# Pacing of the indirect gathers and scatters on the GpSimd queue in the GNN kernel

A Trainium2 kernel in raw Bass, reviewed for correctness before it was run.

## The reference

~~~python
import numpy as np
import jax
import jax.numpy as jnp
def _softmax(x, axis=-1):
    return jax.nn.softmax(x, axis=axis)
def _gelu(x):
    return jax.nn.gelu(x, approximate=True)
def _silu(x):
    return jax.nn.silu(x)
def _sigmoid(x):
    return jax.nn.sigmoid(x)
def _layernorm(x, axis=-1, eps=1e-05):
    m = jnp.mean(x, axis=axis, keepdims=True)
    v = jnp.var(x, axis=axis, keepdims=True)
    return (x - m) / jnp.sqrt(v + eps)
def _scatter_add(tgt, idx, src, axis=0):
    return tgt.at[idx].add(src)
def _segment_sum(src, seg, n):
    return jax.ops.segment_sum(src, seg, n)
kernel_name = 'mk_gnn_resnorm_d2_gnn_r64_44184e'
def setup_inputs(seed: int=0):
    np.random.seed(seed)
    _w = jnp.asarray
    def _rec_inputs():
        import jax
        import jax.numpy as jnp
        _gk = jax.random.key(seed)
        x = -0.000202 + 1 * jax.random.normal(jax.random.fold_in(_gk, 1), (100000, 128), jnp.float32)
        src = jax.random.randint(jax.random.fold_in(_gk, 2), (25000,), 0, 100000, jnp.int32)
        dst = jnp.minimum((100000 * jax.random.uniform(jax.random.fold_in(_gk, 3), (25000,)) ** 2.0).astype(jnp.int32), 99999)
        _o = jnp.argsort(dst, stable=True)
        src = src[_o]
        dst = dst[_o]
        return (x, src, dst)
    x, src, dst = _rec_inputs()
    def _L0_gnn_setup():
        import jax, jax.numpy as jnp
        import numpy as np
        N_NODES = 50000
        N_EDGES = 9375
        D_IN = 128
        D_OUT = 128
        key = jax.random.key(seed)
        k1, k2, k3, k4 = jax.random.split(key, 4)
        x = jax.random.normal(k1, (N_NODES, D_IN), dtype=jnp.float32)
        edge_index = jax.random.randint(k2, (2, N_EDGES), 0, N_NODES, dtype=jnp.int64)
        W1 = jax.random.normal(k3, (2 * D_IN, D_OUT), dtype=jnp.float32) * (1.0 / np.sqrt(2 * D_IN))
        b1 = jnp.zeros((D_OUT,), dtype=jnp.float32)
        W2 = jax.random.normal(k4, (D_OUT, D_OUT), dtype=jnp.float32) * (1.0 / np.sqrt(D_OUT))
        b2 = jnp.zeros((D_OUT,), dtype=jnp.float32)
        return {'x': x, 'edge_index': edge_index, 'W1': W1, 'b1': b1, 'W2': W2, 'b2': b2}
    _L0_gnn_all = _L0_gnn_setup()
    _L0_gnn_in = {k: v for k, v in _L0_gnn_all.items() if k in ('W1', 'b1', 'W2', 'b2')}
    del _L0_gnn_all
    def _L1_gnn_setup():
        import jax, jax.numpy as jnp
        import numpy as np
        N_NODES = 50000
        N_EDGES = 12500
        D_IN = 128
        D_OUT = 128
        key = jax.random.key(seed)
        ks = jax.random.split(key, 8)
        x = jax.random.normal(ks[0], (N_NODES, D_IN), dtype=jnp.float32)
        edge_index = jax.random.randint(ks[1], (2, N_EDGES), 0, N_NODES, dtype=jnp.int64)
        s = 1.0 / np.sqrt(D_IN)
        so = 1.0 / np.sqrt(D_OUT)
        W1 = jax.random.uniform(ks[2], (D_IN, D_OUT), jnp.float32, -s, s)
        b1 = jax.random.uniform(ks[3], (D_OUT,), jnp.float32, -s, s)
        W2 = jax.random.uniform(ks[4], (D_OUT, D_OUT), jnp.float32, -so, so)
        b2 = jax.random.uniform(ks[5], (D_OUT,), jnp.float32, -so, so)
        Wres = jax.random.uniform(ks[6], (D_IN, D_OUT), jnp.float32, -s, s)
        bres = jax.random.uniform(ks[7], (D_OUT,), jnp.float32, -s, s)
        return {'x': x, 'edge_index': edge_index, 'W1': W1, 'b1': b1, 'W2': W2, 'b2': b2, 'Wres': Wres, 'bres': bres}
    _L1_gnn_all = _L1_gnn_setup()
    _L1_gnn_in = {k: v for k, v in _L1_gnn_all.items() if k in ('W1', 'b1', 'W2', 'b2', 'Wres', 'bres')}
    del _L1_gnn_all
    return {'x': x, 'src': src, 'dst': dst, 'L0_gnn_W1': _L0_gnn_in['W1'], 'L0_gnn_b1': _L0_gnn_in['b1'], 'L0_gnn_W2': _L0_gnn_in['W2'], 'L0_gnn_b2': _L0_gnn_in['b2'], 'L1_gnn_W1': _L1_gnn_in['W1'], 'L1_gnn_b1': _L1_gnn_in['b1'], 'L1_gnn_W2': _L1_gnn_in['W2'], 'L1_gnn_b2': _L1_gnn_in['b2'], 'L1_gnn_Wres': _L1_gnn_in['Wres'], 'L1_gnn_bres': _L1_gnn_in['bres']}
def reference(x, src, dst, L0_gnn_W1, L0_gnn_b1, L0_gnn_W2, L0_gnn_b2, L1_gnn_W1, L1_gnn_b1, L1_gnn_W2, L1_gnn_b2, L1_gnn_Wres, L1_gnn_bres):
    import jax
    import jax.numpy as jnp
    def _L0_gnn_ref(x, edge_index, W1, b1, W2, b2):
        import jax, jax.numpy as jnp
        import numpy as np
        N_NODES = 50000
        N_EDGES = 9375
        D_IN = 128
        D_OUT = 128
        row, col = (edge_index[0], edge_index[1])
        x_col = x[col]
        feat = jnp.concatenate([x_col, x[row] - x_col], axis=-1)
        h = jax.nn.relu(feat @ W1 + b1)
        messages = h @ W2 + b2
        out = jax.ops.segment_max(messages, col, num_segments=x.shape[0])
        out = jnp.where(jnp.isneginf(out), jnp.zeros_like(out), out)
        return out
    def _L1_gnn_ref(x, edge_index, W1, b1, W2, b2, Wres, bres):
        import jax, jax.numpy as jnp
        import numpy as np
        N_NODES = 50000
        N_EDGES = 12500
        D_IN = 128
        D_OUT = 128
        src = edge_index[0]
        dst = edge_index[1]
        agg = jax.ops.segment_sum(x[src], dst, num_segments=x.shape[0])
        h = x + agg
        h = jnp.maximum(h @ W1 + b1, 0.0) @ W2 + b2
        res = x @ Wres + bres
        return res + h
    edge_index = jnp.stack([src, dst])
    x = _layernorm(x + _L0_gnn_ref(x, edge_index, L0_gnn_W1, L0_gnn_b1, L0_gnn_W2, L0_gnn_b2), axis=-1)
    x = _layernorm(x + _L1_gnn_ref(x, edge_index, L1_gnn_W1, L1_gnn_b1, L1_gnn_W2, L1_gnn_b2, L1_gnn_Wres, L1_gnn_bres), axis=-1)
    return x
_drawn_inputs = setup_inputs
def setup_inputs(seed=0):
    import zlib
    import numpy as np
    out = dict(_drawn_inputs(seed))
    spreads = {'L0_gnn_b1': (0.0, 0.32), 'L0_gnn_b2': (0.0, 0.1)}
    factors = {'L1_gnn_b1': 3.307}
    for name, (base, spread) in spreads.items():
        noise = np.random.default_rng([zlib.crc32(name.encode()), seed]).standard_normal(out[name].shape)
        drawn = base * np.exp(spread * noise) if base else spread * noise
        out[name] = jnp.asarray(drawn.astype(out[name].dtype))
    for name, factor in factors.items():
        out[name] = (out[name] * factor).astype(out[name].dtype)
    return out
~~~

## The kernel before

This version passed the check below.

Parts that the change does not touch are left out, as marked.

~~~python
from contextlib import ExitStack
import concourse.bass as bass
from concourse import mybir
FP32 = mybir.dt.float32
BF16 = mybir.dt.bfloat16
FP16 = mybir.dt.float16
I32 = mybir.dt.int32
ALU = mybir.AluOpType
ACT = mybir.ActivationFunctionType
AX = mybir.AxisListType
P = 128
EPS = 1e-5
TILES = 4
ROWS = TILES * P
SLOTS = 4
BIG = 1 << 21
LOWEST = -3.0e38
PART = 512
def gnn_program(nc, x, src, dst, e_w1, e_b1, e_w2, e_b2, w1, b1, w2, b2, wres, bres, out):
    N, D = x.shape
    E = src.shape[0]
    UNITS = -(-N // ROWS)
    BODIES = UNITS // SLOTS
    assert UNITS == BODIES * SLOTS and N % 32 == 0
    GROUPS = -(-E // ROWS)
    OF_PARITY = [len(range(q, GROUPS, 2)) for q in range(2)]
    ETILES = GROUPS * TILES
    FULL = E // P
    REST = E - FULL * P
    STEPS = GROUPS + 3
    HEAD = 8
    FIRST_A = HEAD + STEPS
    BORDER = FIRST_A + GROUPS // 2
    FIRST_B = BORDER + SLOTS
    FIRST_C = FIRST_B + STEPS
    SRC_FIRST = GROUPS - 7
    LAST = BODIES - 1
    assert FIRST_C + SLOTS < UNITS and D == P and N <= PART * PART
    ctx = ExitStack()
    with ctx:
        def sb(name, shape, dt=FP32):
            return ctx.enter_context(nc.sbuf_tensor(name, shape, dt))
        def ps(name):
            return ctx.enter_context(nc.psum_tensor(name, [P, ROWS], FP32))
        def sem(name):
            return ctx.enter_context(nc.semaphore(name))
        def sems(name, n):
            return [sem(f"{name}{i}") for i in range(n)]
        x1e_table = nc.dram_tensor("x1e_table", [2 * GROUPS * ROWS, D], FP32, kind="Internal").ap()
        x1eT_spill = nc.dram_tensor("x1eT_spill", [P, GROUPS * ROWS], FP32, kind="Internal").ap()
        src_dram = nc.dram_tensor("src_dram", [ETILES, P], FP32, kind="Internal").ap()
        mask_dram = nc.dram_tensor("mask_dram", [2, ETILES, P], BF16, kind="Internal").ap()
        ident = sb("ident", [P, P])
        center = sb("center", [P, P])
        raw = sb("raw", [P, 6, P])
        W1A, W1B, EW2, W1R, W2R, RES = range(6)
        wd = sb("wd", [P, P])
        wc1 = sb("wc1", [P, P])
        wc2 = sb("wc2", [P, P])
        wcr = sb("wcr", [P, P])
        wtmp = sb("wtmp", [P, 3, P])
        bias_cols = sb("bias_cols", [P, 3])
        brow = sb("brow", [P, 3, P])
        bsum = sb("bsum", [P, 2])
        eps_col = sb("eps_col", [P, 1])
        shared = sb("shared", [P, 6, ROWS])
        index_rows = shared[:, :, :].rearrange("p n d -> p (n d)")[:, 0:20 * P]
        index_rows = index_rows.rearrange("p (a n h e) -> p a n h e", a=2, n=5, h=2)
        idx_in = index_rows[:, 0].bitcast(I32)
        idx_f = index_rows[:, 1]
        same = sb("same", [P, 2, P])
        mask_rows = sb("mask_rows", [P, 2, 2, P], BF16)
        idx = sb("idx", [P, 4, 2 * P], I32)
        WHOLE = E // ROWS
        assert WHOLE % SLOTS == 0
        last_dst = sb("last_dst", [1, WHOLE], I32)
        stores_16 = sb("stores_16", [1, WHOLE], I32)
        x_in = sb("x_in", [P, SLOTS, ROWS])
        x1 = sb("x1", [P, 2, ROWS])
        xT = sb("xT", [P, SLOTS, ROWS])
        hT = sb("hT", [P, 2, ROWS])
        o_rows = sb("o_rows", [P, SLOTS, ROWS])
        bn_a = sb("bn_a", [P, 2, TILES, 6])
        mv = sb("mv", [P, SLOTS, 3 * TILES, 2])
        sd = sb("sd", [P, SLOTS, 3 * TILES])
        rs = sb("rs", [P, SLOTS, 3 * TILES])
        junk = sb("junk", [P, 2, ROWS])
        edge_rows = sb("edge_rows", [P, ETILES * P])
        xd_rows = sb("xd_rows", [P, SLOTS, ROWS])
        xsT = sb("xsT", [P, 2, ROWS])
        xdT = sb("xdT", [P, 2, ROWS])
        ehT = sb("ehT", [P, 2, ROWS])
        x1eT = sb("x1eT", [P, 2, ROWS])
        scanT, zT, x1e_rows = shared[:, 0:2, :], shared[:, 2:4, :], shared[:, 4:6, :]
        mask = sb("mask", [P, 2, ROWS], BF16)
        bn_z = sb("bn_z", [P, TILES, 6])
        bn_x = sb("bn_x", [P, 2, TILES, 6])
        mv_e = sb("mv_e", [P, 2, 2 * TILES, 2])
        sd_e = sb("sd_e", [P, 2, 2 * TILES])
        rs_e = sb("rs_e", [P, 2, 2 * TILES])
        zsT_sum = scanT
        sumT = xsT
        eh2T = ehT
        src_bc = sb("src_bc", [P, SLOTS, ROWS])
        steps = shared[:, 2:6, :].bitcast(FP16).rearrange("p n (h d) -> p n h d", h=2)
        match = sb("match", [P, 2, ROWS], FP16)
        deltas = sb("deltas", [P, 2, 2, P], FP16)
        first = sb("first", [P, 2])
        place_w = sb("place_w", [P, 4], FP16)
        row_number = sb("row_number", [P, 1], I32)
        src_value, valid = ehT[:, 0, 0:2 * P], ehT[:, 0, 2 * P:4 * P]
        int_parts = ehT[:, 1, :].bitcast(I32).rearrange("p (a n) -> p a n", a=2)
        parts = x1eT[:, 0, :].rearrange("p (a n) -> p a n", a=2)
        parts_above = x1eT[:, 1, :].rearrange("p (a n) -> p a n", a=2)
        places = shared[:, 0, 0:2 * ETILES].rearrange("p (n c) -> p n c", c=2)
        own_row, to_match = shared[:, 1, 0:ETILES], shared[:, 1, ETILES:2 * ETILES]
        psT = ps("psT")
        psH = ps("psH")
        psY = [ps("psY0"), ps("psY1")]
        psE = [ps(f"psE{i}") for i in range(4)]
        s_w = sem("weights_loaded")
        s_i = sem("indices_loaded")
        s_is = sem("src_indices_loaded")
        s_iz = sem("index_pads_written")
        s_last = sem("last_dst_loaded")
        s_c = sem("constants_built")
        s_turn = sem("scatter_turn")
        s_c2 = sem("center_built")
        s_dv = sem("setup_vector_steps")
        s_pe = sem("setup_tensor_steps")
        s_mst = sem("masks_stored")
        s_srcst = sem("src_values_stored")
        s_above = sem("parts_above_loaded")
        s_deltas = sem("deltas_built")
        s_place = sem("places_ready")
        s_rown = sem("row_numbers_written")
        s_paused = sem("pauses_taken")
        s_issued = sem("descriptors_written")
        s_own = sem("own_rows_written")
        src_loaded = sems("src_loaded", SLOTS)
        steps_done = sem("steps_done")
        cand_done = sem("cand_done")
        match_done = sem("match_done")
        pos_done = sem("pos_done")
        places_done = sem("places_done")
        x_loaded = sems("x_loaded", SLOTS)
        stored = sems("stored", SLOTS)
        bn1_done = sem("bn1_done")
        var1_done = sem("var1_done")
        x1_done = sem("x1_done")
        t_done = sem("t_done")
        xT_done = sem("xT_done")
        w1_done = sem("w1_done")
        hT_done = sem("hT_done")
        y_done = sem("y_done")
        var2_done = sem("var2_done")
        std_done = sem("std_done")
        rstd_done = sem("rstd_done")
        o_done = sem("o_done")
        src_gathered = sems("src_gathered", SLOTS)
        dst_gathered = sems("dst_gathered", SLOTS)
        mask_loaded = sems("mask_loaded", 2)
        tx_done = sem("tx_done")
        xsT_done = sem("xsT_done")
        xdT_done = sem("xdT_done")
        eh_done = sem("eh_done")
        ehT_done = sem("ehT_done")
        m_done = sem("m_done")
        max_done = sem("max_done")
        zT_done = sem("zT_done")
        bt_done = sem("bt_done")
        bnz_done = sem("bnz_done")
        bnx_done = sem("bnx_done")
        vare_done = sem("vare_done")
        stde_done = sem("stde_done")
        rstde_done = sem("rstde_done")
        x1e_done = sem("x1e_done")
        scaled_done = sem("scaled_done")
        xt_done = sem("xt_done")
        x1eT_done = sem("x1eT_done")
        spilled = sems("spilled", 2)
        tabled = sems("tabled", 2)
        own_tabled = sems("own_tabled", 2)
        z_gathered = sems("z_gathered", SLOTS)
        maskb_loaded = sems("maskb_loaded", 2)
        x1eT_loaded = sems("x1eT_loaded", 2)
        zt_done = sem("zt_done")
        sum_done = sem("sum_done")
        hsum_done = sem("hsum_done")
        we_done = sem("we_done")
        eh2_done = sem("eh2_done")
        ye_done = sem("ye_done")
        vary_done = sem("vary_done")
        res_done = sem("res_done")
        final = sems("final", SLOTS)
        SRC_IDX_STEP = 2
        WEIGHT_STEPS = SRC_IDX_STEP + 7
        SRC_STEP = WEIGHT_STEPS + 2
        SCAT_STEP = WEIGHT_STEPS + 4
        MASK_STEP = WEIGHT_STEPS + 6
        IDX_STEP = WEIGHT_STEPS + 7
        PARTS_STEP = IDX_STEP + 4
        SETUP_STEPS = PARTS_STEP + 1
        BODY_SHIFT = (SLOTS * ROWS).bit_length() - 1
        assert SLOTS * ROWS == 1 << BODY_SHIFT
        HALF = P * P
        A_ROWS, B_ROWS, Y_ROWS = slice(0, TILES), slice(TILES, 2 * TILES), slice(2 * TILES, 3 * TILES)
        def is_unit(n):
            return 0 <= n < UNITS
        def is_group(g):
            return 0 <= g < GROUPS
        def wait(eng, s, n):
            if n > 0:
                eng.wait_ge(s, n)
        def tiles(ap):
            return ap.rearrange("p (t d) -> p t d", t=TILES)
        def cut(t):
            return slice(t * P, (t + 1) * P)
        def group_rows(g):
            return edge_rows[:, g * ROWS:(g + 1) * ROWS]
        def joint(s):
            return slice(0 if s >= 2 else TILES, 2 * TILES if s <= GROUPS else TILES)
        def is_joint(s):
            return 1 <= s <= GROUPS + 1
        def roots_of(n, y=False):
            first = 0 if is_unit(n + 2) else TILES
            last = 3 * TILES if y else 2 * TILES if is_unit(n - 3) else TILES
            return slice(first, last)
        def walk(head, dense, lead_s, step_s, lead_a, step_a, lead_b, step_b, lead_b_early=False):
            for n in range(HEAD):
                head(n)
            lead_s()
            for s in range(STEPS):
                step_s(s, HEAD + s)
            lead_a()
            for s in range(STEPS):
                step_a(s, FIRST_A + s // 2 if s // 2 < BORDER - FIRST_A else None, s % 2)
            if lead_b_early:
                lead_b()
            for n in range(BORDER, FIRST_B):
                dense(n)
            if not lead_b_early:
                lead_b()
            for s in range(STEPS):
                step_b(s, FIRST_B + s)
            for n in range(FIRST_C, UNITS + 3):
                dense(n)
        block = ctx.enter_context(nc.Block(no_gpsimd_drain=True))
        @block.sync
        def _(sp):
            def rows_of(a, n):
                base = min(n * ROWS, N - ROWS)
                return a[base:base + ROWS, :].rearrange("(p r) d -> p (r d)", p=P)
            def load(n):
                if is_unit(n):
                    wait(sp, x1_done, n - SLOTS + 1)
                    sp.dma_start(x_in[:, n % SLOTS, :], rows_of(x, n)).then_inc(x_loaded[n % SLOTS], 16)
            def store(n):
                if is_unit(n):
                    wait(sp, o_done, n + 1)
                    if n == UNITS - 1:
                        sp.wait_ge(stored[(n - 1) % SLOTS], 16 * ((n - 1) // SLOTS + 1))
                    sp.dma_start(rows_of(out, n), o_rows[:, n % SLOTS, :]).then_inc(stored[n % SLOTS], 16)
            def dense(n):
                load(n + SLOTS)
                store(n - 4)
                if n == UNITS + 2:
                    store(n - 3)
            def store_sources():
                sp.wait_ge(s_dv, SRC_STEP)
                for h in range(2):
                    rows = P if h == 0 else ETILES - P
                    sp.dma_start(src_dram[h * P:h * P + rows, :], src_value[0:rows, cut(h)]).then_inc(s_srcst, 16)
            def store_masks():
                sp.wait_ge(s_dv, MASK_STEP)
                for m in range(2):
                    for h in range(2):
                        rows = P if h == 0 else ETILES - P
                        sp.dma_start(mask_dram[m, h * P:h * P + rows, :], mask_rows[0:rows, m, h, :]).then_inc(s_mst, 16)
            def load_parts_above():
                sp.wait_ge(s_dv, PARTS_STEP)
                sp.dma_start(parts_above[1:P, :, :], parts[0:P - 1, :, :]).then_inc(s_above, 16)
                sp.dma_start(parts_above[0:1, :, P:2 * P], parts[P - 1:P, :, 0:P]).then_inc(s_above, 16)
            def head(n):
                dense(n)
                if n == 2:
                    store_sources()
                if n == 4:
                    store_masks()
                if n == 5:
                    load_parts_above()
            def feed_s(g):
                if is_group(g):
                    wait(sp, match_done, g - 3)
                    sp.dma_start(src_bc[:, g % SLOTS, :], src_dram.rearrange("t e -> (t e)")[g * ROWS:(g + 1) * ROWS]
                                 .unsqueeze(0).broadcast_to([P, ROWS])).then_inc(src_loaded[g % SLOTS], 16)
            def lead_s():
                sp.wait_ge(s_srcst, 32)
                feed_s(0)
                feed_s(1)
            def step_s(s, n):
                dense(n)
                feed_s(s + 2)
            def load_mask(g):
                if is_group(g):
                    wait(sp, max_done, g - 1)
                    sp.dma_start(mask[:, g % 2, :], mask_dram[0].rearrange("t e -> (t e)")[g * ROWS:(g + 1) * ROWS]
                                 .unsqueeze(0).broadcast_to([P, ROWS])).then_inc(mask_loaded[g % 2], 16)
            def store_x1e(g):
                if is_group(g):
                    wait(sp, x1e_done, g + 1)
                    sp.dma_start(x1e_table[g * ROWS:(g + 1) * ROWS, :].rearrange("(t p) d -> p t d", p=P),
                                 tiles(x1e_rows[:, g % 2, :])).then_inc(tabled[g % 2], 16)
            def store_own(g):
                if is_group(g):
                    at = (GROUPS + g) * ROWS
                    wait(sp, scaled_done, g + 1)
                    sp.dma_start(x1e_table[at:at + ROWS, :].rearrange("(t p) d -> p t d", p=P),
                                 tiles(group_rows(g))).then_inc(own_tabled[g % 2], 16)
            def spill(g):
                if is_group(g):
                    wait(sp, x1eT_done, g + 1)
                    sp.dma_start(x1eT_spill[:, g * ROWS:(g + 1) * ROWS], x1eT[:, g % 2, :]).then_inc(spilled[g % 2], 16)
            def lead_a():
                sp.wait_ge(match_done, GROUPS)
                sp.wait_ge(s_mst, 64)
                load_mask(0)
            def step_a(s, n, h):
                if n is not None and h == 0:
                    dense(n)
                spill(s - 3)
                store_own(s - 2)
                store_x1e(s - 2)
                load_mask(s + 1)
            def feed_b(g):
                if is_group(g):
                    wait(sp, sum_done, g - 1)
                    sp.dma_start(mask[:, g % 2, :], mask_dram[1].rearrange("t e -> (t e)")[g * ROWS:(g + 1) * ROWS]
                                 .unsqueeze(0).broadcast_to([P, ROWS])).then_inc(maskb_loaded[g % 2], 16)
                    wait(sp, ye_done, g - 1)
                    sp.dma_start(x1eT[:, g % 2, :], x1eT_spill[:, g * ROWS:(g + 1) * ROWS]).then_inc(x1eT_loaded[g % 2], 16)
            def lead_b():
                for q in range(2):
                    sp.wait_ge(spilled[q], 16 * OF_PARITY[q])
                sp.wait_ge(max_done, GROUPS)
                feed_b(0)
            def step_b(s, n):
                dense(n)
                feed_b(s + 1)
            def load_indices(n, a, done):
                sp.dma_start(idx_in[:, n, 0, :], a[0:HALF].rearrange("(j p) -> j p", p=P)).then_inc(done, 16)
                sp.dma_start(idx_in[0:FULL - P, n, 1, :],
                             a[HALF:FULL * P].rearrange("(j p) -> j p", p=P)).then_inc(done, 16)
                sp.dma_start(idx_in[FULL - P:FULL - P + 1, n, 1, 0:REST],
                             a[FULL * P:E].rearrange("(j p) -> j p", j=1)).then_inc(done, 16)
            sp.wait_ge(s_iz, 1)
            load_indices(0, src, s_is)
            load(0)
            load(1)
            sp.wait_ge(s_iz, 2)
            for n in (1, 2):
                load_indices(n, dst, s_i)
            sp.dma_start(idx_in[:, 3, 0, :], dst[1:HALF + 1].rearrange("(j p) -> j p", p=P)).then_inc(s_i, 16)
            sp.dma_start(idx_in[0:FULL - P, 3, 1, :],
                         dst[HALF + 1:FULL * P + 1].rearrange("(j p) -> j p", p=P)).then_inc(s_i, 16)
            sp.dma_start(idx_in[FULL - P:FULL - P + 1, 3, 1, 0:REST - 1],
                         dst[FULL * P + 1:E].rearrange("(j p) -> j p", j=1)).then_inc(s_i, 16)
            load(2)
            load(3)
            sp.dma_start(idx_in[0:1, 4, 0, 1:P], dst[0:P - 1].rearrange("(j p) -> j p", j=1)).then_inc(s_i, 16)
            sp.dma_start(idx_in[1:P, 4, 0, :], dst[P - 1:HALF - 1].rearrange("(j p) -> j p", p=P)).then_inc(s_i, 16)
            sp.dma_start(idx_in[0:FULL - P, 4, 1, :],
                         dst[HALF - 1:FULL * P - 1].rearrange("(j p) -> j p", p=P)).then_inc(s_i, 16)
            sp.dma_start(idx_in[FULL - P:FULL - P + 1, 4, 1, 0:REST],
                         dst[FULL * P - 1:E - 1].rearrange("(j p) -> j p", j=1)).then_inc(s_i, 16)
            sp.dma_start(last_dst[0:1, :], dst[0:WHOLE * ROWS].rearrange("(o g e) -> o g e", o=1, e=ROWS)[:, :, ROWS - 1],
                         allow_slow_non_contiguous=True).then_inc(s_last, 16)
            walk(head, dense, lead_s, step_s, lead_a, step_a, lead_b, step_b, lead_b_early=True)
            for k in range(SLOTS):
                sp.wait_ge(stored[k], 16 * BODIES)
        @block.gpsimd
        def _(pool):
            nc.gpsimd.memset(idx_in[:, 0, :, :], 0).then_inc(s_iz, 1)
            nc.gpsimd.memset(ident[:, :], 0.0)
            nc.gpsimd.memset(center[:, :], -1.0 / P).then_inc(s_c2, 1)
            nc.gpsimd.memset(idx_in[:, 1, :, :], 0)
            nc.gpsimd.memset(idx_in[:, 2, :, :], BIG)
            nc.gpsimd.memset(idx_in[:, 3:5, :, :], -1).then_inc(s_iz, 1)
            pool.wait_ge(s_c2, 1)
            nc.gpsimd.affine_select(out=ident[:, :], in_=ident[:, :], compare_op=ALU.not_equal, fill=1.0,
                                    base=0, pattern=[[-1, P]], channel_multiplier=1)
            nc.gpsimd.affine_select(out=center[:, :], in_=center[:, :], compare_op=ALU.not_equal, fill=1.0 - 1.0 / P,
                                    base=0, pattern=[[-1, P]], channel_multiplier=1).then_inc(s_c, 1)
            nc.gpsimd.iota(row_number[:, :], pattern=[[0, 1]], base=0, channel_multiplier=1).then_inc(s_rown, 1)
            nc.gpsimd.iota(idx[:, 3, 0:ETILES], pattern=[[P, ETILES]], base=GROUPS * ROWS,
                           channel_multiplier=1).then_inc(s_own, 1)
            pool.wait_ge(s_dv, SRC_IDX_STEP)
            SRC, DST, SCAT, PLACE = range(4)
            issued = [0]
            limit = pool.alloc_register("last_row")
            pool.reg_mov(limit, N - 1)
            def pace(kw):
                issued[0] += 1
                if issued[0] % 2 == 0:
                    kw["engine_sem"] = s_issued
            def issued_pair():
                if issued[0] % 2 == 0:
                    pool.wait_ge(s_issued, issued[0] // 2)
                    pool.nop().then_inc(s_paused, 1)
            def gather(to, table, what, t, done):
                kw = {}
                pace(kw)
                nc.gpsimd.indirect_dma_start(to, None, table, bass.IndirectOffsetOnAxis(idx[:, what, t:t + 1], 0),
                                             **kw).then_inc(done, 16)
                issued_pair()
            def scatter(table, frm, t, done):
                kw = {}
                pace(kw)
                nc.gpsimd.indirect_dma_start(table, bass.IndirectOffsetOnAxis(idx[:, SCAT, t:t + 1], 0), frm, None,
                                             bounds_check=limit, oob_is_err=False, **kw).then_inc(done, 16)
                issued_pair()
            def gather_src(g):
                j, r = divmod(g, SLOTS)
                wait(pool, src_gathered[r], 16 * TILES * j)
                for t in range(TILES):
                    gather(edge_rows[:, cut(g * TILES + t)], x, SRC, g * TILES + t, src_gathered[r])
            def gather_dst(g):
                j, r = divmod(g, SLOTS)
                wait(pool, dst_gathered[r], 16 * TILES * j)
                wait(pool, tx_done, g - SLOTS + 1)
                for t in range(TILES):
                    gather(xd_rows[:, r, cut(t)], x, DST, g * TILES + t, dst_gathered[r])
            for g in range(SRC_FIRST):
                gather_src(g)
                if g == GROUPS // 2:
                    pool.wait_ge(s_dv, IDX_STEP)
                    for d in range(SLOTS):
                        gather_dst(d)
            late = SRC_FIRST
            for g in range(SLOTS, GROUPS):
                gather_dst(g)
                if g % 4 == 0 and late < GROUPS:
                    gather_src(late)
                    late += 1
            assert late == GROUPS
            for q in range(2):
                pool.wait_ge(tabled[q], 16 * OF_PARITY[q])
                pool.wait_ge(own_tabled[q], 16 * OF_PARITY[q])
            pool.wait_ge(s_place, 4)
            for g in range(GROUPS):
                j, r = divmod(g, SLOTS)
                wait(pool, z_gathered[r], 16 * TILES * j)
                for t in range(TILES):
                    gather(edge_rows[:, cut(g * TILES + t)], x1e_table, PLACE, g * TILES + t, z_gathered[r])
            def stores_needed(g):
                top = g + SLOTS - 1
                earlier = pool.value_load(stores_16[0:1, top:top + 1], min_val=0, max_val=16 * LAST)
                return pool.snap(earlier + 16)
            pool.wait_ge(s_dv, SETUP_STEPS)
            count = stores_needed(0)
            for g in range(GROUPS):
                j, r = divmod(g, SLOTS)
                wait(pool, final[r], 16 * TILES * j)
                pool.wait_ge(res_done, g + 1)
                if g < WHOLE and r == 0:
                    for k in range(SLOTS):
                        pool.wait_ge(stored[k], count)
                    pool.nop().then_inc(s_turn, 1)
                elif g == WHOLE:
                    for k in range(SLOTS):
                        pool.wait_ge(stored[k], 16 * BODIES)
                for t in range(TILES):
                    if t == TILES - 1 and r == SLOTS - 1 and g + 1 < WHOLE:
                        count = stores_needed(g + 1)
                    scatter(out, edge_rows[:, cut(g * TILES + t)], g * TILES + t, final[r])
            for r in range(SLOTS):
                pool.wait_ge(final[r], 16 * TILES * len(range(r, GROUPS, SLOTS)))
        @block.vector
        def _(dve):
            v = nc.vector
            step = [0]
            def link(ins):
                step[0] += 1
                ins.then_inc(s_dv, 1)
                dve.wait_ge(s_dv, step[0])
            def stats(bn, rows, done):
                for t in range(TILES):
                    last = v.bn_stats(bn[:, t, :], rows[:, cut(t)])
                last.then_inc(done, 1)
            def center_scale(to, rows, mv, rs, done):
                for t in range(TILES):
                    last = v.tensor_scalar(to[:, cut(t)], rows[:, cut(t)], mv[:, t, 0:1], rs[:, t:t + 1],
                                           ALU.subtract, ALU.mult)
                last.then_inc(done, 1)
            def norm1_stats(n):
                if is_unit(n):
                    dve.wait_ge(x_loaded[n % SLOTS], 16 * (n // SLOTS + 1))
                    stats(bn_a[:, n % 2, :, :], x_in[:, n % SLOTS, :], bn1_done)
            def norm1_var(n):
                if is_unit(n):
                    dve.wait_ge(bn1_done, n + 1)
                    for t in range(TILES):
                        last = v.bn_aggr(mv[:, (n - 2) % SLOTS, t, :], bn_a[:, n % 2, t, :])
                    last.then_inc(var1_done, 1)
            def recip(n, y=False):
                part = roots_of(n, y)
                dve.wait_ge(std_done, n + 3)
                v.reciprocal(rs[:, n % SLOTS, part], sd[:, n % SLOTS, part]).then_inc(rstd_done, 1)
            def norm1_scale(n):
                if is_unit(n):
                    slot = (n - 2) % SLOTS
                    dve.wait_ge(rstd_done, n + 1)
                    wait(dve, t_done, n - 1)
                    center_scale(x1[:, n % 2, :], x_in[:, n % SLOTS, :], mv[:, slot, A_ROWS, :], rs[:, slot, A_ROWS],
                                 x1_done)
            def finish(n):
                if is_unit(n):
                    slot = (n + 3) % SLOTS
                    dve.wait_ge(rstd_done, n + 6)
                    if n == FIRST_B - 3:
                        dve.wait_ge(o_done, n)
                    wait(dve, stored[n % SLOTS], 16 * (n // SLOTS))
                    v.tensor_tensor(tiles(o_rows[:, n % SLOTS, :]), tiles(psY[n % 2][:, :]),
                                    rs[:, slot, B_ROWS].unsqueeze(2).broadcast_to([P, TILES, P]),
                                    ALU.mult).then_inc(o_done, 1)
            def dense(n):
                norm1_scale(n + 1)
                norm1_var(n + 2)
                norm1_stats(n + 3)
                recip(n)
                if n >= FIRST_B:
                    finish(n - 3)
            def compare(g):
                if is_group(g):
                    r = g % SLOTS
                    dve.wait_ge(src_loaded[r], 16 * (g // SLOTS + 1))
                    wait(dve, pos_done, g - SLOTS + 1)
                    v.tensor_scalar(steps[:, r, 0, :], src_bc[:, r, :], first[:, 0:1], None, ALU.is_ge)
                    v.tensor_scalar(steps[:, r, 1, :], src_bc[:, r, :], first[:, 1:2], None,
                                    ALU.is_ge).then_inc(steps_done, 1)
            def find(g):
                if is_group(g):
                    q = g % 2
                    dve.wait_ge(cand_done, g + 1)
                    wait(dve, pos_done, g - 1)
                    v.tensor_tensor(match[:, q, :], psE[q][:, :], src_bc[:, g % SLOTS, :],
                                    ALU.is_equal).then_inc(match_done, 1)
            def keep_places(g):
                if is_group(g):
                    dve.wait_ge(pos_done, g + 1)
                    v.tensor_copy(places[:, g * TILES:(g + 1) * TILES, :],
                                  psE[2 + g % 2][:, 0:2 * TILES]
                                  .rearrange("p (n c) -> p n c", c=2)).then_inc(places_done, 1)
            def lead_s():
                dve.wait_ge(s_above, 32)
                v.tensor_tensor(deltas[:, :, :, :].rearrange("p a h j -> p a (h j)"), parts, parts_above,
                                ALU.subtract).then_inc(s_deltas, 1)
            def step_s(s, n):
                compare(s)
                norm1_scale(n + 1)
                find(s - 2)
                norm1_var(n + 2)
                norm1_stats(n + 3)
                recip(n)
                keep_places(s - 3)
            def lead_a():
                dve.wait_ge(places_done, GROUPS)
                dve.wait_ge(s_own, 1)
                v.tensor_copy(own_row, idx[:, 3, 0:ETILES]).then_inc(s_place, 1)
                dve.wait_ge(s_place, 1)
                v.scalar_tensor_tensor(out=to_match, in0=places[:, :, 0], scalar=-float(P), in1=own_row, op0=ALU.add,
                                       op1=ALU.subtract).then_inc(s_place, 1)
                dve.wait_ge(s_place, 2)
                v.tensor_tensor(to_match, to_match, places[:, :, 1], ALU.mult).then_inc(s_place, 1)
                dve.wait_ge(s_place, 3)
                v.tensor_tensor(idx[:, 3, 0:ETILES], to_match, own_row, ALU.add).then_inc(s_place, 1)
            def z_stats(g):
                if is_group(g):
                    dve.wait_ge(bt_done, g + 1)
                    stats(bn_z, psE[3], bnz_done)
            def xs_stats(g, which):
                if is_group(g):
                    if which[0] == 0:
                        dve.wait_ge(src_gathered[g % SLOTS], 16 * TILES * (g // SLOTS + 1))
                    for t in which:
                        last = v.bn_stats(bn_x[:, g % 2, t, :], edge_rows[:, cut(g * TILES + t)])
                    if which[-1] == TILES - 1:
                        last.then_inc(bnx_done, 1)
            def both_ready(s):
                if is_joint(s):
                    part = joint(s)
                    if part.start == 0:
                        dve.wait_ge(bnz_done, s - 1)
                    if part.stop > TILES:
                        dve.wait_ge(bnx_done, s)
            def both_var(s):
                if is_joint(s):
                    part = joint(s)
                    for n in range(part.start, part.stop):
                        bn = bn_z[:, n, :] if n < TILES else bn_x[:, 1 - s % 2, n - TILES, :]
                        last = v.bn_aggr(mv_e[:, s % 2, n, :], bn)
                    last.then_inc(vare_done, 1)
            def both_recip(s):
                if is_joint(s):
                    part = joint(s)
                    dve.wait_ge(stde_done, s)
                    v.reciprocal(rs_e[:, s % 2, part], sd_e[:, s % 2, part]).then_inc(rstde_done, 1)
            def scale_z(s):
                g = s - 2
# ... lines 610 to 1072 left out
_INS = ["x", "src", "dst", "L0_gnn_W1", "L0_gnn_b1", "L0_gnn_W2", "L0_gnn_b2", "L1_gnn_W1", "L1_gnn_b1",
        "L1_gnn_W2", "L1_gnn_b2", "L1_gnn_Wres", "L1_gnn_bres"]
def kernel(**inputs):
# ... lines 1076 to 1080 left out
    for name in _INS:
        a = np.ascontiguousarray(inputs[name])
        arrays[f"in_{name}"] = a
        args.append(nc.dram_tensor(f"in_{name}", a.shape, mybir.dt.from_np(a.dtype), kind="ExternalInput").ap())
    shape = inputs["x"].shape
    args.append(nc.dram_tensor("out_0", shape, FP32, kind="ExternalOutput").ap())
    gnn_program(nc, *args)
    r = run_bass_kernel_spmd(nc, [arrays], core_ids=[0])
    return r.results[0]["out_0"]
~~~

## The change

The kernel issues its row gathers and the final scatters as indirect DMAs from GpSimd, and it spaces them out in pairs. The old pacing had every second DMA raise `s_issued` once its descriptors were written, then waited on that semaphore and took a counted nop. The new version puts a one-column memset of a scratch tensor, `spare`, on the Pool queue after each pair. The spacing then comes from the engine's own queue, without a semaphore round trip, and two semaphores are freed.

~~~diff
--- before.py
+++ after.py
@@ -62,8 +62,9 @@
         bias_cols = sb("bias_cols", [P, 3])
         brow = sb("brow", [P, 3, P])
         bsum = sb("bsum", [P, 2])
         eps_col = sb("eps_col", [P, 1])
+        spare = sb("spare", [P, 1])
         shared = sb("shared", [P, 6, ROWS])
         index_rows = shared[:, :, :].rearrange("p n d -> p (n d)")[:, 0:20 * P]
         index_rows = index_rows.rearrange("p (a n h e) -> p a n h e", a=2, n=5, h=2)
         idx_in = index_rows[:, 0].bitcast(I32)
@@ -133,10 +134,8 @@
         s_above = sem("parts_above_loaded")
         s_deltas = sem("deltas_built")
         s_place = sem("places_ready")
         s_rown = sem("row_numbers_written")
-        s_paused = sem("pauses_taken")
-        s_issued = sem("descriptors_written")
         s_own = sem("own_rows_written")
         src_loaded = sems("src_loaded", SLOTS)
         steps_done = sem("steps_done")
         cand_done = sem("cand_done")
@@ -400,14 +399,12 @@
             limit = pool.alloc_register("last_row")
             pool.reg_mov(limit, N - 1)
             def pace(kw):
                 issued[0] += 1
-                if issued[0] % 2 == 0:
-                    kw["engine_sem"] = s_issued
+                return kw
             def issued_pair():
                 if issued[0] % 2 == 0:
-                    pool.wait_ge(s_issued, issued[0] // 2)
-                    pool.nop().then_inc(s_paused, 1)
+                    nc.gpsimd.memset(spare[:, :], 0.0)
             def gather(to, table, what, t, done):
                 kw = {}
                 pace(kw)
                 nc.gpsimd.indirect_dma_start(to, None, table, bass.IndirectOffsetOnAxis(idx[:, what, t:t + 1], 0),
~~~

## The check

The check is the build for the chip, then a run in the instruction-level simulator with its race detector on. The run must end, and the outputs must be finite and agree with the reference within bounds. The ways it can end:

A. it passes
B. a data race: two accesses to the same memory (SBUF, PSUM or DRAM) that nothing orders, a PSUM bank conflict among them
C. a semaphore race: a wait that different increments can meet, or an increment or clear that is not ordered with a wait and can change what the wait sees
D. deadlock or hang: instructions wait on each other for ever, whether the build finds the cycle, the simulator stops, or the run times out
E. NaN or inf turns up in an output or on the way
F. wrong values: finite, but they differ from the reference by more than the check allows
G. a read of memory that was never written or still holds another tile's data, or an access out of bounds
H. the build refuses the kernel: no space, an operand or instruction that the hardware rules do not allow, or a check of the builder such as low-precision accumulation
I. the chip stops the program with an error

## The review, before the run

**What the removed wait ordered.** `s_issued` reported that descriptors had been written, not that data had landed. It therefore never protected gathered or scattered rows. Those are ordered by the completion semaphores, which are unchanged.
- `gather_src` waits `src_gathered[r]` at `16 * TILES * j`, which is 64 per earlier group in the slot. Four DMAs of 16 give exactly 64.
- `gather_dst` has the same count on `dst_gathered[r]`, plus `tx_done` before `xd_rows` is reused.
- The second fill of `edge_rows` waits for all of `tabled` and `own_tabled`, and for `s_place` at 4.
- The scatters wait `res_done`, `stored` and `final`.

**Index lifetime.** `idx` columns SRC, DST and SCAT are built before `IDX_STEP` or `SETUP_STEPS`. PLACE is complete at `s_place` 4. Nothing shown rewrites a column after its gathers start, so losing the descriptor wait exposes no write-after-read.

**Semaphores.** `s_issued` and `s_paused` have no user left in the code shown. No waiter loses an increment, so there is no new deadlock. `s_turn` and `stored` are untouched, and so is the register `count`.

**Queue depth.** The old wait did not bound DMAs in flight. The per-slot completion waits did, at 16 per stream, and they remain.

**Space and alignment.** With E = 25000, `GROUPS` is 49 and `ETILES` 196, so `edge_rows` takes 100352 bytes per partition. The SBUF tensors sum to about 204.7 kB, against roughly 213 kB usable according to the Trainium skill's SBUF page. Four more bytes fit. Later tensors stay aligned to 4 bytes even if the allocator does not pad.

**The new buffer, `spare`.** This deserves the least trust. `nc.gpsimd.memset(spare[:, :], 0.0)` writes the same [128, 1] bytes after every second DMA. There are 196 SRC, 196 DST, 196 PLACE and 196 scatter DMAs, 784 in all, so there are 392 memsets of one address.

None carries a `then_inc`, and no wait names one. Inside one gather group, DMAs 2 and 4 are each followed by a memset, and only two `indirect_dma_start` calls lie between them. Those calls raise a DMA semaphore when the transfer ends, and nothing waits on it there. The first pair of writes is already unordered by any semaphore.

Program order on Pool is the only thing left. The rest of the code shown does not rely on that where one engine revisits its own bytes:
- The Pool setup waits `s_c2` before `affine_select` rewrites `ident`.
- The vector setup uses `link`, which waits after each step.
- `norm1_var` waits on `bn1_done`, the vector engine's own semaphore.
- `junk` is given [P, 2, ROWS], which would be wasteful if rewriting one scratch address freely were acceptable.

The Trainium skill's GPSIMD page says consecutive Pool instructions are not a barrier and that completion gates whatever waits on the instruction's semaphore, not the next Pool instruction. That page's stale-read case involves partitions written by different cores. Here each core rewrites its own 16 partitions with the same zero, so the values are harmless. A detector that wants an explicit edge between two writes still sees write against write with none.

The doubt is whether the detector accepts in-order completion on one engine as ordering for write after write. The shown code contains no unsynchronised same-engine rewrite that would prove it does.

**Numerics and uninitialised reads.** `spare` is never read. No computed value depends on the pacing, so outputs would be unchanged if the run completes.

**Repair if it trips.** Give each memset an increment and wait for the previous one, or give each memset its own column.

Chances: A 0.39, B 0.52, C 0.02, D 0.02, E 0.005, F 0.01, G 0.01, H 0.02, I 0.005.

Forecast: B.

## The result

The version failed with a data race.

~~~text
RaceCondition: Single-core race (core 0)
WRITE(spare) without proper synchronization with prior op WRITE(spare) which is Pool instruction #18, but this WRITE is only synchronized with Pool instructions through #14.
Prior Instruction I-1574 :  PL Memset out=[dt.float32@spare_set:[[1, 128], [1, 1]]] mode=Const constant=0 
Current Instruction I-1581 :  PL Memset out=[dt.float32@spare_set:[[1, 128], [1, 1]]] mode=Const constant=0 
~~~

## The repair

A later version passed the same check. Against the failing version:

~~~diff
--- before.py
+++ after.py
@@ -57,19 +57,19 @@
         wd = sb("wd", [P, P])
         wc1 = sb("wc1", [P, P])
         wc2 = sb("wc2", [P, P])
         wcr = sb("wcr", [P, P])
         wtmp = sb("wtmp", [P, 3, P])
         bias_cols = sb("bias_cols", [P, 3])
         brow = sb("brow", [P, 3, P])
         bsum = sb("bsum", [P, 2])
         eps_col = sb("eps_col", [P, 1])
-        spare = sb("spare", [P, 1])
+        spare = sb("spare", [P, 2 * ETILES])
         shared = sb("shared", [P, 6, ROWS])
         index_rows = shared[:, :, :].rearrange("p n d -> p (n d)")[:, 0:20 * P]
         index_rows = index_rows.rearrange("p (a n h e) -> p a n h e", a=2, n=5, h=2)
         idx_in = index_rows[:, 0].bitcast(I32)
         idx_f = index_rows[:, 1]
         same = sb("same", [P, 2, P])
         mask_rows = sb("mask_rows", [P, 2, 2, P], BF16)
         idx = sb("idx", [P, 4, 2 * P], I32)
         WHOLE = E // ROWS
@@ -397,19 +397,20 @@
             SRC, DST, SCAT, PLACE = range(4)
             issued = [0]
             limit = pool.alloc_register("last_row")
             pool.reg_mov(limit, N - 1)
             def pace(kw):
                 issued[0] += 1
                 return kw
             def issued_pair():
                 if issued[0] % 2 == 0:
-                    nc.gpsimd.memset(spare[:, :], 0.0)
+                    at = issued[0] // 2 - 1
+                    nc.gpsimd.memset(spare[:, at:at + 1], 0.0)
             def gather(to, table, what, t, done):
                 kw = {}
                 pace(kw)
                 nc.gpsimd.indirect_dma_start(to, None, table, bass.IndirectOffsetOnAxis(idx[:, what, t:t + 1], 0),
                                              **kw).then_inc(done, 16)
                 issued_pair()
             def scatter(table, frm, t, done):
                 kw = {}
                 pace(kw)
~~~

## Which parts matter

Each of these was run through the same check:

- only the part of the repair at lines 66 to 66 (from `spare = sb("spare", [P, 1])`) of the failing version: failed with a data race, as before
- only the part of the repair at lines 406 to 406 (from `nc.gpsimd.memset(spare[:, :], 0.0)`) of the failing version: was refused by the build ("IndexError: slice (Some(1), Some(2), None) for dimension 1 is out of range [0, 1] for [128, 1] /   line 432, in _: gather_src(g) /   line 424, in gather_src: gather(edge_rows[:, cut(g * TILES + t)], x, SRC, g * TILES + t, src_gathered[r])")

## Why

The fault is the line `nc.gpsimd.memset(spare[:, :], 0.0)` together with the declaration `spare = sb("spare", [P, 1])`. Every second indirect DMA is followed by a write of the same [128, 1] bytes. None of these memsets carries a `then_inc`, so none reports its own end; a wait on a later Pool instruction's increment could still cover one, as `s_c2` on the `center` memset covers the `ident` memset in the setup, but no such wait stands between the first two.

The first two already show it. In `gather_src(0)` the count in `wait(pool, src_gathered[r], 16 * TILES * j)` is zero, and the helper skips it. Four gathers follow. `issued[0]` becomes 2 and a memset is issued. It becomes 4 and the same bytes are written again. Between the two stand two `indirect_dma_start` calls and no wait.

The message says exactly this kind of thing. Both instructions are `PL Memset` on `spare_set` with pattern `[[1, 128], [1, 1]]`, so they overlap completely. The earlier is Pool instruction #18, while the later is "only synchronized with Pool instructions through #14". Standing later in the same queue did not count as ordering for the checker. It wanted an edge reaching #18, and a semaphore wait would be such an edge. The message does not say which trip of the loop the pair belongs to, nor what gave the synchronization through #14.

The repair changes two places, and both are needed:
- The declaration becomes `[P, 2 * ETILES]`. Alone, this failed with the same data race, since `spare[:, :]` still covers the whole tensor at every memset.
- The write becomes `spare[:, at:at + 1]` with `at = issued[0] // 2 - 1`. Alone, the build refused it, because column 1 does not exist in a [128, 1] tensor. Slice 1 to 2 belongs to the fourth DMA, where `at` is 4 // 2 - 1 = 1.

Together they give each memset bytes of its own. E = 25000 gives 49 groups and `ETILES` = 196. SRC, DST, PLACE and scatter take 196 DMAs each, 784 in all, so there are 392 memsets and `at` runs from 0 to 391. `2 * ETILES` is 392, so the width fits exactly and no column is used twice.

The repair adds no synchronization. It removes the overlap, so no pair of memsets needs an order any more. That is a real removal of the conflict, although the conflict could not have changed a value: every memset writes 0.0, and `spare` has no reader.

The removal of `s_issued` and `s_paused` is not what has to be undone. The repaired version passes without them, so the check needs neither the descriptor wait nor the nop. The added `return kw` has no effect, because both callers ignore the value.

An alternative would be a semaphore increment on each memset and a wait for it before the next one (not run). It would bring back a round trip of the kind the change removed.

The evidence does not settle whether the memsets pace the descriptor generation as the old wait did. No timing and no run on hardware is shown.

## On a chip

Only the checker objects, as far as the evidence goes: every memset writes the same 0.0 and nothing reads `spare`, so no order of the writes changes a result. This rests on the code and on the Trainium skill's GPSIMD page, by which each core serves its own 16 partitions of every instruction and takes the next one as it finishes its share. No run on hardware is shown.

## The review in hindsight

The review was right in letter and place. The deciding step was "None carries a `then_inc`, and no wait names one", joined to the count of 392 memsets on one address. It also looked between two successive memsets and found only two DMA calls, and its second proposed repair, a column for each memset, is the one that passed.

Its supporting evidence was weaker than it looked. `affine_select` reads `ident` as well as rewriting it, and `norm1_var` reads the `bn_a` that `norm1_stats` wrote, so those waits guard reads after writes. They do not show that a bare write after write is refused. The shape of `junk` says little, since its users are among the lines left out. That left a large chance on a pass, and the review admitted that the shown code could not settle how the detector treats in-order work on one engine.

The check bears out that the removed wait was not the fault: the repaired version passes without `s_issued` and `s_paused`.

## What to carry to other kernels

When a change adds a dummy instruction with a throwaway output, treat that output as a real buffer and ask what orders each write after the one before it. The race detector refused two memsets of the same bytes on one engine with no synchronization that ordered the second after the first, although both wrote the same constant and nobody read it. Separate bytes for each write passed this check without any semaphore on the writes, but the allocation and the index must change together, with the width counted against the number of trips.
